# A change to a kernel

A Trainium2 kernel in raw Bass. Each change is traced through the code before it is run; then its result is given, and at the end why.

## The inputs

The reference program's inputs, by name, type and shape:

~~~text
x: float32 [8, 256, 256]
ctx_1024: float32 [8, 256, 256]
g_xattn: float32 [2]
g_ffn: float32 [2]
L0_ffn_gate_w: float32 [32, 256]
L0_ffn_gate_bias: float32 [32]
L0_ffn_w_gate: float32 [32, 128, 256]
L0_ffn_w_up: float32 [32, 128, 256]
L0_ffn_w_down: float32 [32, 256, 128]
L0_ffn_sh_gate: float32 [256, 256]
L0_ffn_sh_up: float32 [256, 256]
L0_ffn_sh_down: float32 [256, 256]
L1_xattn_Wq: float32 [256, 256]
L1_xattn_bq: float32 [256]
L1_xattn_Wk: float32 [256, 256]
L1_xattn_bk: float32 [256]
L1_xattn_Wv: float32 [256, 256]
L1_xattn_bv: float32 [256]
L1_xattn_Wo: float32 [256, 256]
L1_xattn_bo: float32 [256]
L1_ffn_gate_w: float32 [2, 256]
L1_ffn_w1: float32 [2, 256, 1024]
L1_ffn_b1: float32 [2, 1024]
L1_ffn_w2: float32 [2, 1024, 256]
L1_ffn_b2: float32 [2, 256]
L1_ffn_sw1: float32 [256, 1024]
L1_ffn_sb1: float32 [1024]
L1_ffn_sw2: float32 [1024, 256]
L1_ffn_sb2: float32 [256]
~~~

## The kernel

This version passes the check below. Parts that the changes do not touch are left out, as marked.

~~~python
from contextlib import ExitStack
import concourse.bass as bass
from concourse import mybir
F32 = mybir.dt.float32
F16 = mybir.dt.float16
BF16 = mybir.dt.bfloat16
I32 = mybir.dt.int32
ALU = mybir.AluOpType
ACT = mybir.ActivationFunctionType
AX = mybir.AxisListType
ds = bass.ds
P = 128
B, S, D = 8, 256, 256
TOK = B * S
NT = TOK // P
KC = D // P
CH = 512
NC = TOK // CH
CT = CH // P
E, INNER, GROUPS, TOP_GROUPS, TOP_K = 32, 128, 8, 4, 8
# ... lines 21 to 24 left out
HEADS, DH, WINDOW = 16, 16, 64
SPAN = P + WINDOW
# ... lines 27 to 34 left out
QD = 2 * D
W1_COLS = BLOCKS * 2 * D
ATT_COLS = KC * (QD + QD + D + D)
REST = W1_COLS + ATT_COLS
PIECES = 16
PW = REST // PIECES
WS = 64.0
# ... lines 42 to 63 left out
        self.engine, self.sem, self.at = engine, sem, 0
    def inc(self, ins):
        ins.then_inc(self.sem, 1)
        self.at = self.at + 1
# ... lines 68 to 70 left out
def since(engine, sem, count):
    if not isinstance(count, int) or count > 0:
        engine.wait_ge(sem, count)
def flat(t):
    return t[:, :, :].rearrange("p a n -> p (a n)")
def one(a):
    return a.rearrange("p a n -> p (a n)")
def two_layers(nc, x, ctx_in, ctxT_in, wexp, wrest, rows_in, cols_in, out):
    st = ExitStack()
    with st:
# ... lines 81 to 113 left out
        wr_hi, wr_lo = big[:, 0:REST], big[:, REST:2 * REST]
        uT_hi, uT_lo, sT_hi, sT_lo = (
# ... lines 116 to 119 left out
        stage = sb("stage", [P, 4, D])
# ... lines 121 to 123 left out
        pc_raw = sb("pc_raw", [P, PW])
# ... lines 125 to 127 left out
        H_lo = sb("H_lo", [P, 4, CH], F16)
# ... lines 129 to 136 left out
        headsel = sb("headsel", [P, HEADS, P], BF16)
# ... lines 138 to 146 left out
        nmT = sb("nmT", [P, 2 * P], BF16)
# ... lines 148 to 172 left out
        tile_no, before, ones16 = wide[:, 0:8 * TILES], wide[:, 8 * TILES:8 * TILES + P], \
# ... lines 174 to 208 left out
        aT = act_s[:, :, :].bitcast(F16).rearrange("p a (s k n) -> p a s k n", s=2, k=KC)
# ... lines 210 to 223 left out
        tq = sT_hi[:, 0, :].bitcast(F32)
        tk = sT_hi[:, 1, :].bitcast(F32)
        HEAD = 2 * SPAN + WINDOW
        P_hi = [one(sT_lo)[:, n * 2 * HEAD:(n + 1) * 2 * HEAD] for n in range(4)]
        P_lo = [flat(ew_raw).bitcast(F16)[:, n * 2 * HEAD:(n + 1) * 2 * HEAD] for n in range(3)] + [qa[:, 2, 0:2 * HEAD]]
        def spans(t):
            return t.rearrange("p (h n) -> p h n", h=2)
        def both_spans(t):
            first = spans(t)
            return bass.AP(tensor=first.tensor, offset=first.offset,
                           ap=[first.ap[0], first.ap[1], [SPAN + WINDOW, 2], [1, SPAN]])
        qh = qa[:, 1, :]
        qs = [flat(H_hi)[:, 0:1024], qa[:, 0, :]]
# ... lines 237 to 244 stand in the diff
        cT_hi, cT_lo = cT[:, 0, :, :], cT[:, 1, :, :]
        cx = decs
        ctx_raw = flat(TM)
        A_Q = W1_COLS
        A_K = A_Q + KC * QD
        A_V = A_K + KC * QD
        A_O = A_V + KC * D
        ps = st.enter_context(nc.psum_tensor("ps", [P, 8, 512], F32))
        ps16 = [ps[:, n, :].bitcast(F16) for n in range(8)]
        HTt = [act_s[:, n, 2 * P:4 * P].bitcast(F16) for n in range(2)]
# ... lines 255 to 296 left out
        q_done, k_done, v_done = sem("q_done"), sem("k_done"), sem("v_done")
        tq_done, tk_done, qh_done, kh_done = sem("tq_done"), sem("tk_done"), sem("qh_done"), sem("kh_done")
        v_out, v_hi_done = sem("v_out"), sem("v_hi_done")
        q_ready, k_ready, v_ready = sem("q_ready"), sem("k_ready"), sem("v_ready")
        rows_done, max_done = sem("rows_done"), sem("max_done")
        nm_turned, nm_hi_done, nm_ready = sem("nm_turned"), sem("nm_hi_done"), sem("nm_ready")
        sT_done, exp_done = sem("sT_done"), sem("exp_done")
        p_hi_done, p_split, av_done, av_read = sem("p_hi_done"), sem("p_split"), sem("av_done"), sem("av_read")
        cx_ready, cx_turned, c_hi_done, c_split = sem("cx_ready"), sem("cx_turned"), sem("c_hi_done"), sem("c_split")
        o_done, x_added = sem("o_done"), sem("x_added")
# ... lines 307 to 309 left out
        floor_done, floor_added = sem("floor_done"), sem("floor_added")
        r2_hi_done, r2_lo_done, x3_stored = sem("r2_hi_done"), sem("r2_lo_done"), sem("x3_stored")
        GATED, RANKED, LISTED = 1, 2, 3
# ... lines 313 to 319 stand in the diff
        EVICT_AT = {8: 6, 9: 7}
        EARLY_ROWS = {(B - 2, 1): 0, (B - 2, 4): 1, (B - 2, 6): 2, (B - 1, 0): 3, (B - 1, 1): 4, (B - 1, 4): 5}
# ... lines 322 to 327 left out
        def rows_home(n):
            return (rows_st, 0) if n in (0, 1, 2, 4) else (stage, 1 if n == 6 else 0)
        def at_step(table, b, n):
            return table.get((b, n)) if isinstance(b, int) else None
        HALF = NT // 2
        EARLY = 4
# ... lines 334 to 339 stand in the diff
            return n if n < 2 else 5 + (n - 2) % 3
        def later(i):
            return not isinstance(i, int) or i > 0
# ... lines 343 to 352 left out
        def within(b):
            return not isinstance(b, int) or b < B
# ... lines 355 to 413 left out
        def _(pool):
# ... lines 415 to 428 left out
            for qt in range(2):
                v = maskb[:, qt, :].rearrange("p (h q) -> p h q", h=2)
                step.inc(nc.gpsimd.affine_select(out=v, in_=v, pattern=[[0, 2], [-1, SPAN]],
                                                 base=WINDOW * (1 + qt), channel_multiplier=1,
                                                 compare_op=ALU.is_ge, fill=NEG))
                step.wait()
                step.inc(nc.gpsimd.affine_select(out=v, in_=v, pattern=[[0, 2], [1, SPAN]],
                                                 base=WINDOW * (1 - qt), channel_multiplier=-1,
# ... lines 437 to 463 left out
            def rows_lo(n):
                pool.wait_ge(rows_hi_done, n + 1)
                nc.gpsimd.tensor_tensor(H16[:, 2 * n:2 * n + 2, D:2 * D], R[:, 2 * n:2 * n + 2, :],
                                        H16[:, 2 * n:2 * n + 2, 0:D], ALU.subtract).then_inc(rows_lo_done, 1)
            def set_lo(m):
                hi, lo = set_home(m)
                pool.wait_ge(raw_hi_done, m + 1)
                nc.gpsimd.tensor_tensor(lo, raw[m % RAWS], hi, ALU.subtract).then_inc(raw_split[m % RAWS], 1)
# ... lines 472 to 522 left out
            def fetch(b, g):
                if b:
                    pool.wait_ge(z_added, 16 * (b - 1) + 4 * g + 4)
                t = 2 * b + g // 2
                for k in range(4 * (g % 2), 4 * (g % 2) + 4):
                    nc.gpsimd.indirect_dma_start(
                        out=Z[:, (g // 2) * TOP_K + k, :], out_offset=None, in_=y_rows,
                        in_offset=bass.IndirectOffsetOnAxis(ap=slot_of[:, t * TOP_K + k:t * TOP_K + k + 1], axis=0))\
                        .then_inc(z_moved[g], 16)
            for q in range(BODY):
# ... lines 533 to 541 stand in the diff
                                        V2[par][:, :, 0:DH], ALU.subtract).then_inc(v_ready, 1)
            def add_bias(b):
                pool.wait_ge(turns[1].rows_ready, b + 1)
                xb = X[:, 2 * b:2 * b + 2, :]
                nc.gpsimd.tensor_tensor(xb, xb, tgb[:, 0, :].unsqueeze(1).broadcast_to([P, 2, D]), ALU.add)\
                    .then_inc(bias_added, 1)
            def rows2_lo(n):
                pool.wait_ge(r2_hi_done, n + 1)
                t, at = rows_home(n)
                nc.gpsimd.tensor_tensor(H2[:, n, :, D:2 * D], t[:, 2 * at:2 * at + 2, :],
# ... lines 552 to 585 stand in the diff
                pool.wait_ge(ctx_split, 2)
# ... lines 587 to 589 left out
                step.inc(nc.gpsimd.iota(lane2, pattern=[[1, P]], base=0, channel_multiplier=0,
                                        allow_small_or_imprecise_dtypes=True))
                step.inc(nc.gpsimd.iota(tok2_i, pattern=[[1, NT]], base=0, channel_multiplier=NT))
                step.inc(nc.gpsimd.iota(step_i, pattern=[[1, STEPS2]], base=-1, channel_multiplier=0))
                step.inc(nc.gpsimd.iota(tile2_i, pattern=[[1, 2 * STEPS2]], base=-2, channel_multiplier=0))
                step.wait()
                step.inc(nc.gpsimd.affine_select(out=before2, in_=before2, pattern=[[1, P]], base=0,
# ... lines 597 to 604 left out
            def add_bias2(c):
                pool.wait_ge(turns[2].rows_ready, 2 * c + 2)
                pool.wait_ge(floor_added, 1)
# ... lines 608 to 662 left out
        def _(act):
# ... lines 664 to 670 left out
            nc.scalar.activation(gw_hi[:, :], cols[:, C_GW:C_GW + KC * E], ACT.Copy, scale=WS).then_inc(gw_split, 1)
# ... lines 672 to 706 left out
            def hidden_hi(u):
                act.wait_ge(prod_done, u + 1)
                since(act, down_done, 1 + u % 2 if u >= 4 else 0)
                nc.scalar.activation(H_hi[:, u % 4, :], prod[:, u % 2, :], ACT.Copy).then_inc(H_hi_done, 1)
# ... lines 711 to 728 left out
            nc.scalar.activation(lg, ps[:, 7, :], ACT.Tanh, scale=0.5 / WS).then_inc(gate_tanh_done, 1)
# ... lines 730 to 744 left out
            def tile_turned(s, q):
                act.wait_ge(g_turned, s + 1)
                since(act, gu_done, s - 1)
                nc.scalar.activation(gT[:, q % 2, :], ps16[q % 2], ACT.Copy).then_inc(gt_done, 1)
            def tile_silu(s, q):
                act.wait_ge(gu_done, s + 1)
                since(act, tprod_done, s - 1)
                nc.scalar.activation(act_s[:, q % 2, 0:2 * P].rearrange("p (j n) -> p j n", j=2),
                                     ps[:, 2 + q % 2, :].rearrange("p (j w n) -> p j w n", j=2, w=2)[:, :, 0, :],
                                     ACT.Silu, scale=1.0 / WS).then_inc(tsilu_done, 1)
# ... lines 755 to 777 left out
            for n in range(2):
                nc.scalar.activation(one(uT_hi)[:, n * TOK:n * TOK + TOK], ctx_raw[:, n * TOK:n * TOK + TOK], ACT.Copy)\
# ... lines 780 to 782 left out
            def query(b):
# ... lines 784 to 804 stand in the diff
                    .then_inc(c_hi_done, 1)
            def values_hi(b, par):
                act.wait_ge(v_out, b + 1)
                since(act, av_done, 8 * b - 8)
                nc.scalar.activation(V2[par][:, :, 0:DH], vt.rearrange("p (n d) -> p n d", d=DH), ACT.Copy)\
                    .then_inc(v_hi_done, 1)
            def query_rows(b):
                act.wait_ge(shift_ready, b + 3)
                since(act, turns[1].turned, b)
                for h in range(2):
                    c = ds(2 * b + h, 1)
                    last = nc.scalar.activation(rows_st[:, h, :], one(X[:, c, :]), ACT.Identity, bias=shift[:, c],
                                                scale=rstd[:, c])
                last.then_inc(turns[1].rows_ready, 1)
            def rows2_hi(n):
                act.wait_ge(turns[2].rows_ready, n + 1)
                t, at = rows_home(n)
                nc.scalar.activation(H2[:, n, :, 0:D], t[:, 2 * at:2 * at + 2, :], ACT.Copy)\
                    .then_inc(r2_hi_done, 1)
            def probabilities_hi(b, n):
                act.wait_ge(exp_done, 8 * b + n + 1)
                since(act, av_done, 8 * b + n - 3)
                nc.scalar.activation(both_spans(P_hi[n % 4]), PT[:, n % 4, :, :].rearrange("p h (t q) -> p h t q", t=2),
                                     ACT.Copy).then_inc(p_hi_done, 1)
            def attend(b, par):
                for n in range(8):
                    act.wait_ge(sT_done, 8 * b + n + 1)
                    since(act, p_split, 8 * b + n - 3)
# ... lines 833 to 840 stand in the diff
                        query_turn_hi(b + 2, par)
                    k = at_step(EARLY_EVICT, b, n)
                    if k is not None:
                        rows2_hi(k)
                        turn_hi(turns[2], k, EARLY_BANK[k])
# ... lines 846 to 859 stand in the diff
            query_rows(0)
# ... lines 861 to 865 left out
            query_turn_hi(1, 1)
# ... lines 867 to 880 stand in the diff
                since(act, h_split, n - 1)
                if n < FIRST:
                    u = n % UB
                    nc.scalar.activation(act_s[:, n % 2, :], ps[:, n % 2, :], ACT.Relu,
                                         bias=cols[:, C_B1 + u:C_B1 + u + 1], scale=1.0 / WS).then_inc(relu_done, 1)
                else:
                    k, u = (n - FIRST) // UB, n % UB
                    act.wait_ge(route_step, BIASES)
                    nc.scalar.activation(act_s[:, n % 2, 0:SU], ps[:, n % 2, 0:SU], ACT.Relu,
                                         bias=bias2[:, k, u:u + 1], scale=1.0 / WS).then_inc(relu_done, 1)
# ... lines 891 to 905 left out
        def _(dve):
# ... lines 907 to 945 left out
            def even_rows(n):
                c = 2 * n
                nc.vector.tensor_scalar(R[:, c, :], X[:, c, :], mean[:, c:c + 1], rstd[:, c:c + 1],
                                        ALU.subtract, ALU.mult).then_inc(turns[0].rows_ready, 1)
# ... lines 950 to 992 left out
            nc.vector.scalar_tensor_tensor(gw_lo[:, :], cols[:, C_GW:C_GW + KC * E], WS, gw_hi[:, :], ALU.mult,
                                           ALU.subtract).then_inc(gw_split, 1)
# ... lines 995 to 1005 left out
            def turn_lo(t, n, bank):
                dve.wait_ge(t.hi_done, n + 1)
                cut = ds(n * 2 * P, 2 * P)
                nc.vector.tensor_tensor(hT_lo[:, :, cut], ps[:, bank, :].rearrange("p (k n) -> p k n", k=KC),
                                        hT_hi[:, :, cut], ALU.subtract).then_inc(t.lo_done, 1)
            def set_lo(m):
                hi, lo = set_home(m)
# ... lines 1013 to 1020 left out
            def piece_lo(n):
                dve.wait_ge(pc_hi_done, n + 1)
                w = slice(PIECE_ORDER[n] * PW, PIECE_ORDER[n] * PW + PW)
                nc.vector.scalar_tensor_tensor(wr_lo[:, w], piece_room[n], WS, wr_hi[:, w],
                                               ALU.mult, ALU.subtract).then_inc(pc_split, 1)
# ... lines 1026 to 1197 left out
            def more_constants():
# ... lines 1199 to 1206 left out
                nc.vector.tensor_tensor(gd_lo[:, :], gd[:, :], gd_hi[:, :], ALU.subtract).then_inc(gd_ready, 1)
# ... lines 1208 to 1231 left out
            def tile_hidden_lo(s, q):
                dve.wait_ge(th_hi_done, s + 1)
                nc.vector.tensor_tensor(H_lo[:, q % BODY, 0:2 * P], prod[:, q % 2, 0:2 * P],
                                        H_hi[:, q % BODY, 0:2 * P], ALU.subtract).then_inc(th_lo_done, 1)
# ... lines 1236 to 1282 left out
            for t in P_hi + P_lo[3:]:
                last = nc.vector.memset(spans(t)[:, :, SPAN:SPAN + WINDOW], 0.0)
            dve.wait_ge(pc_split, 3)
            last = nc.vector.memset(one(nm_parts.rearrange("p t j r -> p t (j r)")), 0.0)
            step.inc(last)
            step.wait()
            def split_queries(b, par):
                dve.wait_ge(qh_done, b + 1)
                since(dve, sT_done, 8 * b - 8)
                nc.vector.scalar_tensor_tensor(qs[par], qh, slotm[:, 0:1], tq, ALU.mult, ALU.add).then_inc(q_ready, 1)
            def values_out(b):
# ... lines 1294 to 1300 stand in the diff
                dve.wait_ge(rows_done, 8 * b + n + 1)
                a = 2
                o = nm[:, qt, :].rearrange("p (j g) -> p j g", j=4)[:, 2 * jp:2 * jp + 2, 2 * gp:2 * gp + 2]
                nc.vector.tensor_reduce(o, ps[:, a:a + 2, 0:2 * SPAN].rearrange("p a (g q) -> p a g q", g=2),
                                        AX.X, ALU.max, negate=True).then_inc(max_done, 1)
            def context_lo(b):
                dve.wait_ge(c_hi_done, b + 1)
                nc.vector.tensor_tensor(cT_lo, ps[:, context_bank(b), :].rearrange("p (k n) -> p k n", k=KC), cT_hi,
                                        ALU.subtract).then_inc(c_split, 1)
            def add_attention(b):
# ... lines 1311 to 1313 left out
                nc.vector.scalar_tensor_tensor(xb, ps[:, output_bank(b), :], tgw[:, 1:2], xb, ALU.mult, ALU.add)\
                    .then_inc(x_added, 1)
            def batch_stats(b):
                dve.wait_ge(x_added, b + 1)
                tile_stats(2 * b)
                return tile_stats(2 * b + 1)
            def half_context(b, half):
                dve.wait_ge(av_done, 8 * b + 4 * half + 4)
# ... lines 1322 to 1326 left out
                dve.wait_ge(av_read, 2 * b + half + 1)
# ... lines 1328 to 1334 left out
            def probabilities_lo(b, n):
                dve.wait_ge(p_hi_done, 8 * b + n + 1)
                nc.vector.tensor_tensor(both_spans(P_lo[n % 4]), PT[:, n % 4, :, :].rearrange("p h (t q) -> p h t q", t=2),
                                        both_spans(P_hi[n % 4]), ALU.subtract).then_inc(p_split, 1)
            def part_maxima(b):
# ... lines 1340 to 1342 left out
                step.inc(nc.vector.tensor_copy(nm_parts[:, :, :, 0:GRP], of_part))
                step.wait()
                nc.vector.tensor_tensor(nm_parts[:, :, :, GRP:2 * GRP], of_part, nm_parts[:, :, :, 0:GRP],
# ... lines 1346 to 1352 stand in the diff
                for k in range(4 * (g % 2), 4 * (g % 2) + 4):
                    done = 16 * b + (g // 2) * TOP_K + k
                    since(dve, z_added, done)
                    xt = one(X[:, t, :])
# ... lines 1357 to 1369 left out
            def query_turn_lo(b, par):
                dve.wait_ge(turns[1].hi_done, b + 1)
                nc.vector.tensor_tensor(aT[:, par, 1, :, :], ps[:, 5, :].rearrange("p (k n) -> p k n", k=KC),
                                        aT[:, par, 0, :, :], ALU.subtract).then_inc(turns[1].lo_done, 1)
            def attend(b, par):
                for n in range(8):
                    if within(b + 1):
                        maxima(b + 1, n)
                    if n == 7 and within(b + 1):
# ... lines 1379 to 1382 left out
                        probabilities_lo(b, n - 2)
                    if n == 2 and later(b):
# ... lines 1385 to 1390 stand in the diff
                        add_attention(b - 1)
                    if n == 5 and within(b + 2):
                        query_shift(b + 2)
                    if n == 6 and within(b + 2):
                        query_turn_lo(b + 2, par)
                    if n == 0 and not within(b + 2):
                        if within(b + 1):
# ... lines 1398 to 1405 left out
                    if k is not None:
                        turn_lo(turns[2], k, EARLY_BANK[k])
# ... lines 1408 to 1428 stand in the diff
            query_moments(0)
            values_out(0)
# ... lines 1431 to 1452 left out
            dve.wait_ge(pc_split, PIECES)
            for t in P_lo[:3]:
# ... lines 1455 to 1469 stand in the diff
                dve.wait_ge(bias2_added, c + 1)
                for t in range(CT):
# ... lines 1472 to 1627 left out
        def _(pe):
            def three(o, a_hi, a_lo, b_hi, b_lo, start, stop, **kw):
                nc.tensor.matmul(o, a_hi, b_hi, start=start, stop=False, **kw)
                nc.tensor.matmul(o, a_hi, b_lo, start=False, stop=False, **kw)
                return nc.tensor.matmul(o, a_lo, b_hi, start=False, stop=stop, **kw)
# ... lines 1633 to 1729 left out
            def tile_turn(s, q):
                pe.wait_ge(g_loaded[q], 32 * ((s - q) // BODY) + 32 if isinstance(s, int) else 8 * (s - q) + 32)
# ... lines 1732 to 1791 left out
            with pe.Fori(2, BODIES) as i:
# ... lines 1793 to 1798 left out
            tile_down(TPAIRS - 1, BODY - 1, offsets(BODY - 1))
# ... lines 1800 to 1827 stand in the diff
                return t.rearrange("p (g n) -> p g n", g=4)
            def score_rows(b, par, n):
                qt, gp, jp = n // 4, (n // 2) % 2, n % 2
                if n == 0:
                    pe.wait_ge(q_ready, b + 1)
                    pe.wait_ge(kh_done, b + 1)
                else:
                    pe.wait_ge(max_done, 8 * b + n)
                for jj in range(2):
                    nc.tensor.matmul(ps[:, 2 + jj, 0:2 * SPAN], identb[:, :], maskb[:, qt, :], start=True,
                                     stop=False, skip_group_check=True)
                for gg in range(2):
                    for jj in range(2):
                        sl = slice(32 * (2 * jp + jj), 32 * (2 * jp + jj) + 32)
# ... lines 1842 to 1854 stand in the diff
                    nc.tensor.matmul(ps[:, jj, 0:2 * SPAN].rearrange("p (t q) -> p t q", t=2), identb[:, :],
                                     maskb[:, :, 0:SPAN], start=True, stop=False, skip_group_check=True)
                for kt in range(2):
# ... lines 1858 to 1865 stand in the diff
                                                    stop=(k == 2), skip_group_check=True)
                last.then_inc(sT_done, 1)
            def values(b, par, n):
                g, jp = n // 2, n % 2
                pe.wait_ge(p_split, 8 * b + n + 1)
                if n % 4 == 0:
                    since(pe, av_read, 2 * b + n // 4)
                for jj in range(2):
                    h = 4 * g + 2 * jp + jj
                    w = slice((h % 8) * 2 * HV, (h % 8 + 1) * 2 * HV)
                    for qt in range(2):
                        for kt in range(2):
                            at = jj * HEAD + kt * SPAN + qt * P
                            for k, p in enumerate((P_hi, P_lo)):
                                last = nc.tensor.matmul(ps[:, 6 + qt, w], p[n % 4][:, at:at + P],
                                                        V2[par][:, kt * HEADS + h, :], start=(kt + k == 0),
                                                        stop=(kt + k == 2), skip_group_check=True)
                last.then_inc(av_done, 1)
            def turn_context(b):
                pe.wait_ge(cx_ready, 2 * b + 2)
                if isinstance(b, int) and b == B - 1:
                    pe.wait_ge(turns[2].lo_done, 6)
                for k in range(KC):
                    for qt in range(2):
                        last = nc.tensor.transpose(ps[:, context_bank(b), k * 2 * P + qt * P:k * 2 * P + qt * P + P],
                                                   cx[:, qt, k * P:k * P + P], ident[:, 0:P])
                last.then_inc(cx_turned, 1)
# ... lines 1893 to 1902 stand in the diff
                    for k in range(KC):
                        w = slice(A_O + k * D, A_O + k * D + D)
                        c = slice(qt * P, qt * P + P)
                        last = three(ps[:, output_bank(b), qt * D:qt * D + D], cT_hi[:, k, c], cT_lo[:, k, c], wr_hi[:, w],
                                     wr_lo[:, w], k == 0, k == KC - 1)
                last.then_inc(o_done, 1)
# ... lines 1909 to 1914 stand in the diff
                    last = three(ps[:, 4, 0:D], f_hi, f_lo, wr_hi[:, w], wr_lo[:, w], n == 0, n == 2 * UB - 1)
                last.then_inc(floor_done, 1)
            def gates(n):
                for t in (2 * n, 2 * n + 1):
                    c = slice(t * P, t * P + P)
                    for k in range(KC):
                        last = three(ps[:, 2, t:t + 1], hT_hi[:, k, c], hT_lo[:, k, c], gd_hi[:, k:k + 1],
# ... lines 1922 to 1974 left out
            def second(n, at):
                pe.wait_ge(h_split, n + 1)
                u = n % UB
                if n < FIRST:
                    c = n // UB
                    if n == 0:
                        pe.wait_ge(x_added, B - 1)
                        pe.wait_ge(c_split, B - 1)
# ... lines 1983 to 1987 left out
                    tiles, bank, w_hi, w_lo = CT, 4 + 2 * (c % 2), wr_hi[:, w], wr_lo[:, w]
                else:
# ... lines 1990 to 1992 left out
                    tiles, bank = 2, 4 + k % 2
# ... lines 1994 to 2000 left out
            def first_hidden():
                pe.wait_ge(exp_done, 8 * B)
                hidden(0, None)
                hidden(1, None)
            def turn_maxima(b):
                pe.wait_ge(nm_hi_done, b + 1)
                since(pe, c_split, b - 1)
                if within(b + 1):
                    pe.wait_ge(turns[1].lo_done, b + 2)
# ... lines 2010 to 2016 stand in the diff
                pe.wait_ge(nm_ready, b + 1)
                pe.wait_ge(q_ready, b + 1)
                pe.wait_ge(k_ready, b + 1)
                for n in range(8):
# ... lines 2021 to 2029 stand in the diff
                    if 3 <= n < 7:
# ... lines 2031 to 2036 stand in the diff
                        t, at = rows_home(k)
                        turn(turns[2], k, at, EARLY_BANK[k], t)
                    if n == 6 and within(b + 2):
# ... lines 2040 to 2064 stand in the diff
            pe.wait_ge(tq_done, 1)
            for n in range(8):
# ... lines 2067 to 2081 stand in the diff
                if n + 2 == FIRST:
                    at = expert2()
                if n + 2 < LAST:
                    hidden(n + 2, at)
                for k in TURN_AT:
                    if n == TURN_AT[k]:
                        pe.wait_ge(turns[2].lo_done, k)
                        pe.wait_ge(c_split, B)
                        t, at = rows_home(k)
                        turn(turns[2], k, at, 3, t)
                if n == LOW_GATES:
                    pe.wait_ge(gd_ready, 1)
                    pe.wait_ge(x_added, B)
# ... lines 2095 to 2122 left out
        cut = slice(s * P, s * P + P)
# ... lines 2124 to 2156 left out
~~~

## The check

Each version is built for the chip and then run in the instruction-level simulator with its race detector on. The run must end, and the outputs must be finite and agree with the reference within bounds. A version can fail by a data race, a semaphore race, a deadlock, NaN or inf, wrong values, a read of memory that it has not written, or a refusal by the build. The simulator fills memory that was never written with NaN and refuses most reads of bytes that still belong to an earlier tile.

## Change 1, to the kernel above

~~~diff
--- before.py
+++ after.py
@@ -237,8 +237,9 @@
         nm_parts = pc_raw[:, 0:P].bitcast(BF16).rearrange("p (t j r) -> p t j r", t=2, j=4)
         GRP = HEADS // 4
         nm_sel = headsel[:, 0:GRP, :]
-        kh = [flat(H_lo)[:, n * 1024:n * 1024 + 1024] for n in range(2)]
-        kl = [flat(stage).bitcast(F16)[:, n * 1024:n * 1024 + 1024] for n in range(2)]
+        kh = [flat(H_lo)[:, n * 1024:n * 1024 + 1024] for n in range(2)] + [pc_raw[:, P:P + 512].bitcast(F16)]
+        kl = [flat(stage).bitcast(F16)[:, n * 1024:n * 1024 + 1024] for n in range(2)] + \
+            [one(headsel[:, 4:12, :]).bitcast(F16)]
         V2 = [flat(t)[:, 0:2 * HEADS * 2 * HV].rearrange("p (n d) -> p n d", d=2 * HV) for t in (ew_hi, ew_lo)]
         vt = prod[:, 1, :]
         cT = prod[:, 0, :].bitcast(F16).rearrange("p (s k n) -> p s k n", s=2, k=KC)
@@ -313,7 +314,6 @@
         SECOND, OFFS, HOT = 1, 2, NT + 3
         BIASES, LIST_OUT = HOT + 1, HOT + 2
         G_BASE, IN_BASE, ROWS_BASE = 32 * BODIES, 64 * B, 64
-        LOOPED = (B - 4) // 2 * 2
         GATES_AFTER, FIRST_UNITS = (3, 5), (5, 7)
         ROWS_AT = {6: 6, 7: 7}
         TURN_AT = {6: 7, 7: 8}
@@ -334,6 +334,14 @@
         FFN_EARLY = 12
         def context_bank(b):
             return 5 if within(b + 1) else 3
+        def key_banks(b):
+            return (2, 3) if b < 2 else (4, 4)
+        def query_banks(b):
+            return (0, 1) if b < 2 else (4, 5)
+        def value_bank(b):
+            return 4 if b == 0 else 5
+        def maxima_bank(b):
+            return 5 if b == 0 else 2
         def output_bank(b):
             return 4 if within(b + 1) else 2
         def turn_bank(n):
@@ -533,9 +541,9 @@
                 pool.wait_ge(y_stored[q], 16 * BODIES)
             for g in range(4):
                 fetch(0, g)
-            def keys_lo(b, par):
+            def keys_lo(b):
                 pool.wait_ge(kh_done, b + 1)
-                nc.gpsimd.tensor_tensor(kl[par], tk, kh[par], ALU.subtract).then_inc(k_ready, 1)
+                nc.gpsimd.tensor_tensor(kl[b % 3], tk, kh[b % 3], ALU.subtract).then_inc(k_ready, 1)
             def values_lo(b, par):
                 pool.wait_ge(v_hi_done, b + 1)
                 nc.gpsimd.tensor_tensor(V2[par][:, :, HV:HV + DH], vt.rearrange("p (n d) -> p n d", d=DH),
@@ -552,34 +560,37 @@
                                         H2[:, n, :, 0:D], ALU.subtract).then_inc(r2_lo_done, 1)
             def attend(b, par):
                 if b + 3 < B:
-                    for g in range(4):
-                        fetch(b + 3, g)
+                    fetch(b + 3, 0)
+                    fetch(b + 3, 1)
+                add_bias(b)
+                if b + 3 < B:
+                    fetch(b + 3, 2)
                 if b + 2 < B:
                     inverse_root(7 + b, 2 * b + 4, 2 * b + 6)
+                    keys_lo(b + 2)
                 if b == B - 2:
                     inverse_root(5 + B, 0, FIRST_TILES)
                 if b == B - 1:
                     inverse_root(6 + B, FIRST_TILES, FFN_EARLY)
-                add_bias(b)
+                if b + 1 < B:
+                    values_lo(b + 1, 1 - par)
+                if b + 3 < B:
+                    fetch(b + 3, 3)
                 if b >= B - 2:
                     for n in range(3):
                         rows2_lo(3 * (b - B + 2) + n)
-                if b + 2 < B:
-                    keys_lo(b + 2, par)
-                    values_lo(b + 2, par)
             fetch(1, 0)
             inverse_root(5, 0, 2)
             for g in range(1, 4):
                 fetch(1, g)
-            keys_lo(0, 0)
+            keys_lo(0)
             values_lo(0, 0)
             fetch(2, 0)
             fetch(2, 1)
             inverse_root(6, 2, 4)
             fetch(2, 2)
             fetch(2, 3)
-            keys_lo(1, 1)
-            values_lo(1, 1)
+            keys_lo(1)
             for b in range(B):
                 attend(b, b % 2)
             def routing_constants():
@@ -784,21 +795,24 @@
                 act.wait_ge(q_done, b + 1)
                 since(act, q_ready, b)
                 for g in range(4):
-                    last = nc.scalar.activation(tq[:, g * D:g * D + D], ps[:, g // 2, (g % 2) * D:(g % 2) * D + D],
+                    last = nc.scalar.activation(tq[:, g * D:g * D + D],
+                                                ps[:, query_banks(b)[g // 2], (g % 2) * D:(g % 2) * D + D],
                                                 ACT.Identity, bias=bq4[:, g:g + 1], scale=0.25 / WS)
                 last.then_inc(tq_done, 1)
                 act.wait_ge(tq_done, b + 1)
                 nc.scalar.activation(qh, tq, ACT.Copy).then_inc(qh_done, 1)
-            def key(b, par):
-                act.wait_ge(k_done, b + 1)
+            def key(b, half):
+                act.wait_ge(k_done, 2 * b + half + 1)
                 since(act, k_ready, b)
-                for g in range(4):
+                for g in (2 * half, 2 * half + 1):
                     last = nc.scalar.activation(tk[:, g * D:g * D + D],
-                                                ps[:, 2 + g // 2, (g % 2) * D:(g % 2) * D + D],
+                                                ps[:, key_banks(b)[half], (g % 2) * D:(g % 2) * D + D],
                                                 ACT.Identity, bias=bkc[:, g:g + 1], scale=1.0 / WS)
                 last.then_inc(tk_done, 1)
-                act.wait_ge(tk_done, b + 1)
-                nc.scalar.activation(kh[par], tk, ACT.Copy).then_inc(kh_done, 1)
+                if half:
+                    act.wait_ge(tk_done, 2 * b + 2)
+                    since(act, sT_done, 8 * b - 16)
+                    nc.scalar.activation(kh[b % 3], tk, ACT.Copy).then_inc(kh_done, 1)
             def context_hi(b):
                 act.wait_ge(cx_turned, b + 1)
                 nc.scalar.activation(cT_hi, ps[:, context_bank(b), :].rearrange("p (k n) -> p k n", k=KC), ACT.Copy)\
@@ -833,8 +847,14 @@
                     nc.scalar.activation(PT[:, n % 4, :, :], ps[:, 0:2, 0:2 * SPAN], ACT.Exp).then_inc(exp_done, 1)
                     if n >= 1:
                         probabilities_hi(b, n - 1)
+                    if n == 1 and within(b + 2):
+                        key(b + 2, 0)
                     if n == 2 and later(b):
                         context_hi(b - 1)
+                    if n == 3 and within(b + 2):
+                        key(b + 2, 1)
+                    if n == 4 and within(b + 1):
+                        values_hi(b + 1, 1 - par)
                     if n == 5 and within(b + 2):
                         query_rows(b + 2)
                     if n == 6 and within(b + 2):
@@ -846,14 +866,13 @@
                 probabilities_hi(b, 7)
                 if within(b + 2):
                     query(b + 2)
-                    key(b + 2, par)
-                    values_hi(b + 2, par)
             def query_turn_hi(b, par):
                 act.wait_ge(turns[1].turned, b + 1)
                 nc.scalar.activation(aT[:, par, 0, :, :], ps[:, 5, :].rearrange("p (k n) -> p k n", k=KC), ACT.Copy)\
                     .then_inc(turns[1].hi_done, 1)
             act.wait_ge(bias_rows, 1)
             key(0, 0)
+            key(0, 1)
             for n in range(4, 8):
                 piece_hi(n)
             values_hi(0, 0)
@@ -867,14 +886,10 @@
             for n in range(12, PIECES):
                 piece_hi(n)
             query(1)
+            key(1, 0)
             key(1, 1)
-            values_hi(1, 1)
             act.wait_ge(pc_split, PIECES)
-            attend(0, 0)
-            with act.Fori(0, LOOPED // 2) as i:
-                attend(2 * i + 1, 1)
-                attend(2 * i + 2, 0)
-            for b in range(LOOPED + 1, B):
+            for b in range(B):
                 attend(b, b % 2)
             def relu(n):
                 act.wait_ge(h_done, n + 1)
@@ -1294,7 +1309,7 @@
                 dve.wait_ge(v_done, b + 1)
                 since(dve, v_ready, b)
                 nc.vector.scalar_tensor_tensor(
-                    vt.rearrange("p (k n) -> p k n", k=2), ps[:, 4, :].rearrange("p (k n) -> p k n", k=2), 1.0 / WS,
+                    vt.rearrange("p (k n) -> p k n", k=2), ps[:, value_bank(b), :].rearrange("p (k n) -> p k n", k=2), 1.0 / WS,
                     rows[:, R_BV:R_BV + D].unsqueeze(1).broadcast_to([P, 2, D]), ALU.mult, ALU.add).then_inc(v_out, 1)
             def maxima(b, n):
                 qt, gp, jp = n // 4, (n // 2) % 2, n % 2
@@ -1346,7 +1361,7 @@
                                         ALU.subtract).then_inc(nm_hi_done, 1)
             def turn_maxima(b):
                 dve.wait_ge(nm_turned, b + 1)
-                nc.vector.tensor_copy(nmT[:, :], ps[:, 5, 0:2 * P]).then_inc(nm_ready, 1)
+                nc.vector.tensor_copy(nmT[:, :], ps[:, maxima_bank(b), 0:2 * P]).then_inc(nm_ready, 1)
             def add_rows(b, g):
                 t = ds(2 * b + g // 2, 1)
                 dve.wait_ge(z_moved[g], 64 * b + 64)
@@ -1385,6 +1400,10 @@
                         context_lo(b - 1)
                     if n < 4 and within(b + 2):
                         add_rows(b + 2, n)
+                    if n == 6 and b == 0:
+                        floor_row()
+                    if n == 3 and within(b + 1):
+                        values_out(b + 1)
                     if n == 4 and within(b + 2):
                         query_moments(b + 2)
                     if n == 6 and later(b):
@@ -1408,21 +1427,16 @@
                 if within(b + 1):
                     turn_maxima(b + 1)
                 probabilities_lo(b, 6)
-                if not later(b):
-                    floor_row()
                 probabilities_lo(b, 7)
+                if later(b):
+                    batch_stats(b - 1)
                 if within(b + 2):
                     split_queries(b + 2, par)
-                if later(b):
-                    batch_stats(b - 1)
                 half_context(b, 1)
-                if within(b + 2):
-                    values_out(b + 2)
             def floor_row():
                 dve.wait_ge(floor_done, 1)
                 nc.vector.scalar_tensor_tensor(tgb[:, 1, :], ps[:, 4, 0:D], tgw[:, 3:4], tgb[:, 1, :],
                                                ALU.mult, ALU.add).then_inc(floor_added, 1)
-            STEPS = 9
             for g in range(4):
                 add_rows(0, g)
                 piece_lo(4 + g)
@@ -1455,15 +1469,7 @@
                 last = nc.vector.memset(spans(t)[:, :, SPAN:SPAN + WINDOW], 0.0)
             step.inc(last)
             step.wait()
-            values_out(1)
-            attend(0, 0)
-            base = step.at
-            with dve.Fori(0, LOOPED // 2) as i:
-                for par in (1, 0):
-                    step.at = base + 2 * STEPS * i + STEPS * (1 - par)
-                    attend(2 * i + 2 - par, par)
-            step.at = base + STEPS * LOOPED
-            for b in range(LOOPED + 1, B):
+            for b in range(B):
                 attend(b, b % 2)
             def add_shared2(c):
                 dve.wait_ge(d_done, UB * c + UB)
@@ -1800,28 +1806,38 @@
             pe.wait_ge(consts_ready, IDENTB)
             pe.wait_ge(ctx_split, 2)
             pe.wait_ge(pc_split, 4)
-            def project_wide(at, bank, hi, lo, done):
-                for g in range(4):
+            def project_half(at, half, bank, hi, lo):
+                for g in (2 * half, 2 * half + 1):
                     for k in range(KC):
                         w = slice(at + k * QD + g * P, at + k * QD + g * P + P)
-                        last = three(ps[:, bank + g // 2, (g % 2) * D:(g % 2) * D + D], wr_hi[:, w], wr_lo[:, w],
+                        last = three(ps[:, bank, (g % 2) * D:(g % 2) * D + D], wr_hi[:, w], wr_lo[:, w],
                                      hi(k), lo(k), k == 0, k == KC - 1)
-                    if g == 3:
-                        last.then_inc(done, 1)
+                return last
             def project_queries(b, par):
                 pe.wait_ge(turns[1].lo_done, b + 1)
-                project_wide(A_Q, 0, lambda k: aT[:, par, 0, k, :], lambda k: aT[:, par, 1, k, :], q_done)
-            def project_keys(b):
-                project_wide(A_K, 2, lambda k: uT_hi[:, k, ds(b * S, S)], lambda k: uT_lo[:, k, ds(b * S, S)], k_done)
+                if b >= 2:
+                    pe.wait_ge(x_added, b - 2)
+                    pe.wait_ge(floor_added, 1)
+                for half in range(2):
+                    last = project_half(A_Q, half, query_banks(b)[half], lambda k: aT[:, par, 0, k, :],
+                                        lambda k: aT[:, par, 1, k, :])
+                last.then_inc(q_done, 1)
+            def project_keys(b, half):
+                if b >= 2:
+                    pe.wait_ge(tq_done, b)
+                    pe.wait_ge(tk_done, 2 * b + half)
+                project_half(A_K, half, key_banks(b)[half], lambda k: uT_hi[:, k, ds(b * S, S)],
+                             lambda k: uT_lo[:, k, ds(b * S, S)]).then_inc(k_done, 1)
             def project_values(b):
-                since(pe, v_ready, b)
-                since(pe, x_added, b - 2)
-                since(pe, floor_added, b - 1 if isinstance(b, int) and b < 3 else 0)
+                if b:
+                    pe.wait_ge(c_split, b - 1)
+                    pe.wait_ge(tq_done, b + 1)
+                    pe.wait_ge(nm_ready, b)
                 for kt in range(2):
                     for k in range(KC):
                         w = slice(A_V + k * D, A_V + k * D + D)
                         c = ds(b * S + kt * P, P)
-                        last = three(ps[:, 4, kt * D:kt * D + D], uT_hi[:, k, c], uT_lo[:, k, c], wr_hi[:, w],
+                        last = three(ps[:, value_bank(b), kt * D:kt * D + D], uT_hi[:, k, c], uT_lo[:, k, c], wr_hi[:, w],
                                      wr_lo[:, w], k == 0, k == KC - 1)
                 last.then_inc(v_done, 1)
             def by_group(t):
@@ -1842,13 +1858,13 @@
                         last = nc.tensor.matmul(
                             ps[:, 2 + jj, gg * SPAN:gg * SPAN + SPAN],
                             by_group(qs[par])[sl, 2 * gp + gg, qt * P:qt * P + P],
-                            by_group(kh[par])[sl, 2 * gp + gg, qt * WINDOW:qt * WINDOW + SPAN],
+                            by_group(kh[b % 3])[sl, 2 * gp + gg, qt * WINDOW:qt * WINDOW + SPAN],
                             start=False, stop=(gg == 1), skip_group_check=True)
                 last.then_inc(rows_done, 1)
             def score_columns(b, par, n):
                 g, jp = n // 2, n % 2
-                if n == 0 and within(b + 1):
-                    pe.wait_ge(tq_done, b + 2)
+                if n == 0 and b == 0:
+                    pe.wait_ge(tq_done, 2)
                 else:
                     pe.wait_ge(exp_done, 8 * b + n)
                 for jj in range(2):
@@ -1858,8 +1874,8 @@
                     at = slice(kt * WINDOW, kt * WINDOW + SPAN)
                     keys = slice(kt * P, kt * P + P)
                     q = by_group(qs[par])[:, g, at]
-                    for k, (a, m) in enumerate(((nm_sel[:, g, :], nmT[:, at]), (by_group(kh[par])[:, g, keys], q),
-                                                (by_group(kl[par])[:, g, keys], q))):
+                    for k, (a, m) in enumerate(((nm_sel[:, g, :], nmT[:, at]), (by_group(kh[b % 3])[:, g, keys], q),
+                                                (by_group(kl[b % 3])[:, g, keys], q))):
                         for jj in range(2):
                             sl = slice(32 * (2 * jp + jj), 32 * (2 * jp + jj) + 32)
                             last = nc.tensor.matmul(ps[:, jj, kt * SPAN:kt * SPAN + SPAN], a[sl], m[sl], start=False,
@@ -1893,10 +1909,9 @@
             def project_out(b):
                 pe.wait_ge(c_split, b + 1)
                 if within(b + 2):
-                    pe.wait_ge(v_ready, b + 3)
-                elif within(b + 1):
-                    pe.wait_ge(v_ready, B)
-                    pe.wait_ge(x_added, b)
+                    pe.wait_ge(tk_done, 2 * min(b + 4, B))
+                if b == 0:
+                    pe.wait_ge(floor_added, 1)
                 if isinstance(b, int) and b == B - 1:
                     pe.wait_ge(turns[2].lo_done, 6)
                 for qt in range(2):
@@ -1909,6 +1924,7 @@
             def floor_rows():
                 pe.wait_ge(gd_ready, 2)
                 pe.wait_ge(pc_split, PIECES)
+                pe.wait_ge(tk_done, 6)
                 for n in range(2 * UB):
                     w = slice((UB + n) * 2 * D + D, (UB + n + 1) * 2 * D)
                     f_hi, f_lo = (f[:, n:n + 1].broadcast_to([P, P]) for f in (floor_hi, floor_lo))
@@ -2010,7 +2026,7 @@
                 if isinstance(b, int) and b == B - 1:
                     pe.wait_ge(turns[2].lo_done, 3)
                 for qt in range(2):
-                    last = nc.tensor.matmul(ps[:, 5, qt * P:qt * P + P], nm_parts[:, qt, :, :].rearrange("p j r -> p (j r)"),
+                    last = nc.tensor.matmul(ps[:, maxima_bank(b), qt * P:qt * P + P], nm_parts[:, qt, :, :].rearrange("p j r -> p (j r)"),
                                             identb[:, :], start=True, stop=True, skip_group_check=True)
                 last.then_inc(nm_turned, 1)
             def attend(b, par):
@@ -2021,9 +2037,15 @@
                     score_columns(b, par, n)
                     if within(b + 1):
                         score_rows(b + 1, 1 - par, n)
+                    if n == 0 and within(b + 2):
+                        project_keys(b + 2, 0)
                     if n == 1 and later(b):
                         turn_context(b - 1)
-                    if n == 3 and later(b):
+                    if n == 2 and within(b + 2):
+                        project_keys(b + 2, 1)
+                    if n == 3 and within(b + 1):
+                        project_values(b + 1)
+                    if n == 4 and later(b):
                         project_out(b - 1)
                     if n == 3:
                         pe.wait_ge(v_ready, b + 1)
@@ -2031,6 +2053,7 @@
                         values(b, par, n - 3)
                     k = at_step(EARLY_TURN, b, n)
                     if k is not None:
+                        pe.wait_ge(v_out, B)
                         since(pe, turns[2].lo_done, k - 1 if k in (4, 5) else k)
                         if k == 0:
                             pe.wait_ge(c_split, B - 2)
@@ -2040,25 +2063,22 @@
                         query_turn(b + 2)
                     if n == 5 and not later(b):
                         floor_rows()
+                values(b, par, 4)
+                if within(b + 2):
+                    project_queries(b + 2, par)
                 if within(b + 1):
                     turn_maxima(b + 1)
-                values(b, par, 4)
-                if within(b + 2):
-                    pe.wait_ge(exp_done, 8 * b + 8)
-                    project_queries(b + 2, par)
                 values(b, par, 5)
                 if not within(b + 1):
                     first_hidden()
-                if within(b + 2):
-                    project_keys(b + 2)
                 values(b, par, 6)
-                if within(b + 2):
-                    project_values(b + 2)
                 values(b, par, 7)
             def query_turn(b):
-                since(pe, c_split, b - 2)
+                if b >= 2:
+                    pe.wait_ge(v_out, b)
                 turn(turns[1], b, 0, 5, rows_st)
-            project_keys(0)
+            project_keys(0, 0)
+            project_keys(0, 1)
             project_values(0)
             query_turn(0)
             project_queries(0, 0)
@@ -2067,15 +2087,11 @@
                 score_rows(0, 0, n)
                 if n == 5:
                     query_turn(1)
-                    project_values(1)
             project_queries(1, 1)
             turn_maxima(0)
-            project_keys(1)
-            attend(0, 0)
-            with pe.Fori(0, LOOPED // 2) as i:
-                attend(2 * i + 1, 1)
-                attend(2 * i + 2, 0)
-            for b in range(LOOPED + 1, B):
+            project_keys(1, 0)
+            project_keys(1, 1)
+            for b in range(B):
                 attend(b, b % 2)
             at = None
             for n in range(LAST):
~~~

### Trace

1. Hunks, in order.
- `kh` and `kl` get a third buffer, in `pc_raw[:, P:P + 512]` and `headsel[:, 4:12, :]`.
- `LOOPED` goes. Helpers `key_banks`, `query_banks`, `value_bank` and `maxima_bank` arrive.
- Pool: `keys_lo` uses `b % 3`, `attend` is reordered, and `values_lo(b + 1)` replaces b + 2.
- ACT: `key` is split into halves (`k_done` and `tk_done` count two per batch), `values_hi(b + 1)` runs at n = 4, and loops are unrolled.
- DVE: bank helpers are used, `floor_row` moves to n = 6, `values_out(b + 1)` to n = 3, `batch_stats` goes before `split_queries`, and the loop is unrolled.
- PE: projections move into steps 0, 2 and 3, `project_out` to n = 4, with waits replaced, early turns given `v_out`, and loops unrolled.

2. Third key buffer, size. `pc_raw[:, P:P + 512]` in F32 becomes 1024 F16 values and needs PW >= 640. PW = (BLOCKS·512 + 3072)/16 = 32·BLOCKS + 192, so BLOCKS >= 14 is needed. Its definition is left out. `floor_rows` slices up to `(UB + n + 1) * 2 * D` with n = 2·UB - 1, so BLOCKS is at least 3·UB; UB is left out too. `FIRST_UNITS = (5, 7)` hints at UB = 8, hence 24 blocks and PW = 960, but does not prove it. The other slice, 8·128 BF16, is exactly 1024 F16.

3. Third buffer, contents. `nm_parts` takes columns 0:P of `pc_raw`, and `nm_sel` takes headsel 0:4, so both are disjoint from the new views. Could a weight piece still occupy `pc_raw`? ACT waits `pc_split, PIECES` before `attend(0)`, where `key(2, 1)` first writes `kh[2]`; the pool writes `kl[2]` after `kh_done` 3. Another printed user of headsel 4:12 does not appear.

4. Reuse modulo 3. `key(b, 1)` waits `sT_done, 8 * b - 16`: for b = 3 that is 8, all of `score_columns(0)`, the last reader of buffer 0; for b = 5 it is 24. `kl[b % 3]` is written only after `kh_done`, so it inherits that order. Does the tail change, where `rows_home` writes into `stage`? Batches 6 and 7 use 6 % 3 = 0 and 7 % 3 = 1, the same buffers as under par. That suspicion ends there.

5. Counts. Each `project_keys` half adds 1 to `k_done`, and `key` waits 2b + half + 1. `tk_done` reaches 2b + 2 after both halves. `k_ready`, `kh_done` and `v_ready` still rise once per batch. The DVE `step.at` is now a plain count, since every trip is Python.

6. Bank 4, first trip. `project_values(0)` fills it and DVE reads it. `project_keys(2, 0)` in `attend(0)` waits `tk_done` 4 and `tq_done` 2. ACT ran `values_hi(0, 0)`, which waits `v_out` 1, before `key(1, 1)`, so the read is ordered. Half 1 waits `tk_done` 5, which is ACT's read of half 0. `floor_rows` waits 6; `project_queries(2)` waits `floor_added`.

7. Bank 4, middle trip b = 3. `project_keys(5, 0)` waits `tq_done` 5, covering `query(4)`. `project_out(2)` waits `tk_done` 2·min(6, 8) = 12, both halves of key 5. `project_queries(5)` waits `x_added` 3, the evacuation of `project_out(2)`. The chain is closed by counts at each link.

8. Bank 4, last trip. `project_out(6)` lost `pe.wait_ge(x_added, b)`. Does it overwrite bank 4 before `add_attention(5)` reads it? It waits `c_split` 7, incremented by `context_lo(6)` in DVE `attend(7)` at n = 2. Before that, `batch_stats(5)` at the end of DVE `attend(6)` executes `dve.wait_ge(x_added, b + 1)` with value 6. The read is complete before `c_split` 7 can arrive, so the removed wait is covered.

9. Bank 5. For b = 1: `turn_context(0)` follows `project_keys(3, 0)`, which waited `tq_done` 3, so queries 2 in bank 5 are read. `project_values(2)` waits `c_split` 1. `query_turn(3)` waits `v_out` 3. `project_queries(3)` waits `turns[1].lo_done` 4. For b = 0, `project_values(1)` waits `nm_ready` 1, because `maxima_bank(0)` is 5.

10. Banks 0 to 3. Queries 0 and 1 alone use 0 and 1, and `score_columns(0, 0)` waits `tq_done` 2; later batches wait `exp_done` 8b. Maxima in bank 2 are written after `nm_hi_done`, so every row maximum has been read, and the next `score_rows` comes after `nm_ready`. Keys 1 in banks 2 and 3 are covered by `kh_done` 2.

11. Values buffers. `values_hi(b + 1, 1 - par)` waits `av_done` 8b, which ends `values(b - 1)`, the previous owner of that V2. `vt` is guarded by `since(dve, v_ready, b)`.

12. Deadlock, `attend(1)`. PE n = 3 needs `c_split` 1 from DVE n = 2, which needs ACT's `context_hi(0)` at n = 2, which needs `sT_done` 11 and the turn at PE n = 1. All lie earlier on PE. ACT n = 3 needs `k_done` 8 from PE n = 2. ACT n = 4 needs `v_out` 3 from DVE n = 3, which needs `v_done` 3 from PE n = 3 and `v_ready` 2 from the preceding pool trip. DVE n = 6 needs `o_done` 1 from PE n = 4. No edge points forward.

13. Pool order, `attend(0)`: `fetch(3, 0..2)` needs DVE steps 0 to 2, `inverse_root(7)` presumably the moments at n = 4, `keys_lo(2)` ACT n = 3, `values_lo(1)` ACT n = 4. `query_shift(2)` at DVE n = 5 needs only the root, queued before the later waits. In `attend(0)`, `floor_row` at DVE n = 6 needs `floor_done`, issued at PE n = 5 without needing that step.

14. Last batches. Early turns wait `v_out` 8, produced by `values_out(7)` from `project_values(7)` at PE (6, 3). If `EARLY_TURN` had an entry at (6, 2) or earlier, PE would hang. That table is left out; turn 0 follows row 0 at (6, 1) and waits `c_split` 6, and in step 3 the projection is issued before the turn. Pool rows2_lo(0) now sits behind `values_lo(7)`, which needs ACT (6, 4) and DVE (6, 3); a row 1 write at DVE (6, 4) waiting for it would still clear. `turn_maxima(7)` still waits `turns[2].lo_done` 3.

15. Order matters within an engine: the Trainium skill's TensorE page states that matmuls start and complete in program order, which supports step 4's use of `sT_done`, and cT reuse: `turn_context(b)` follows `project_out(b - 1)`, so `cx_turned` implies the earlier cT reads ended.

16. Weighing. No printed line yields a failure. The riskiest new access is `project_out(6)` into bank 4, closed by `dve.wait_ge(x_added, b + 1)` in `batch_stats` ahead of `c_split` 7. Residual doubt rests on unseen `EARLY_TURN` (a hang) and on the width of `pc_raw` (a build failure). The forecast is a pass.

Verdict before the run: it passes the check (chance of passing: 75 in 100).

### Result

The version passed the check. It also gave the right result on a Trainium2 chip.

## Why change 1 passed

A near version deadlocked:

~~~text
DeadlockException: Deadlock detected!
simulate(): machine quiescent with 44 timeline(s) still parked — deadlock:
  core 0 I-1241: parked on SemWait { wait: SyncWait { sync_type: semaphore, id: 198, ant_name: Some("z_added"), wait_mode: sem_ge_imm, wait_value: Some(52), wait_reg: None }, receive_overhead_ns: 8 }
  core 0 I-2283: parked on SemWait { wait: SyncWait { sync_type: semaphore, id: 211, ant_name: Some("q_done"), wait_mode: sem_ge_imm, wait_value: Some(3), wait_reg: None }, receive_overhead_ns: 4 }
[cut]
~~~

From that version to this one:

~~~diff
--- before.py
+++ after.py
@@ -1401,4 +1401,6 @@
                     if n < 4 and within(b + 2):
                         add_rows(b + 2, n)
+                    if n == 6 and b == 0:
+                        floor_row()
                     if n == 3 and within(b + 1):
                         values_out(b + 1)
@@ -1426,6 +1428,4 @@
                     turn_maxima(b + 1)
                 probabilities_lo(b, 6)
-                if not later(b):
-                    floor_row()
                 probabilities_lo(b, 7)
                 if later(b):
@@ -1925,4 +1925,5 @@
                 pe.wait_ge(gd_ready, 2)
                 pe.wait_ge(pc_split, PIECES)
+                pe.wait_ge(tk_done, 6)
                 for n in range(2 * UB):
                     w = slice((UB + n) * 2 * D + D, (UB + n + 1) * 2 * D)
~~~

The easiest place to break was the end of trip 0. PE now issues `project_queries(b + 2, par)` before `turn_maxima(b + 1)`. `project_queries(2)` waits `pe.wait_ge(floor_added, 1)`, because `query_banks(2)` is (4, 5) and `floor_rows` writes bank 4. Only DVE's `floor_row()` increments `floor_added`.

The near version kept `floor_row()` after DVE's `turn_maxima(1)`, which waits `nm_turned` 2. PE raises that only after `project_queries(2)`, which waits for `floor_added`. This is a cycle: each engine's queue holds the instruction the other needs behind its own wait.

The printed parked waits fit. `q_done` 3 is ACT's `query(2)`, waiting for `project_queries(2)`. `z_added` 52 is the pool's `fetch(4, 0)`: 16·3 + 0 + 4, raised by DVE's `add_rows` in trip 1, which DVE never reaches. The PE and DVE waits are likely among the cut lines.

The passing version runs `floor_row()` at DVE n = 6 of trip 0, ahead of `turn_maxima(1)`. `floor_done` comes from PE n = 5, so the chain points backwards. The rule comes from the code's per-engine order and waits.

The other difference, `pe.wait_ge(tk_done, 6)`, keeps bank 4 from being overwritten before ACT reads key half 1. `exp_done` 5, waited on at n = 5, likely covers that already. A version without only this wait: not run.

The trace in hindsight. The forecast rested mainly on steps 6 to 10 (banks) and 12 to 13 (cycles). Step 13 met the deciding move: "floor_row at DVE n = 6 needs floor_done, issued at PE n = 5". It did not follow `project_queries(2)` and `turn_maxima(1)` to the cycle that the old place would make. Step 12 walks only steps of `attend(1)` up to n = 6, so the trip's end went untested for deadlock.

Step 2 rested on BLOCKS and UB, step 14 on `EARLY_TURN`, all left out. The pass settles both doubts in the simulator: the build accepted the `pc_raw` view, and no early turn hung. The chip run gave the right result too.

To carry over. When a change reorders work on one engine and adds a wait there, check on the signalling engine that the increment does not stand behind a wait for the work just moved later, at the ends of trips too.
